# A change to a kernel

A Trainium2 kernel in Tile for eight cores. Each change is traced through the code before it is run; then its result is given, and at the end why.

## The inputs

From the reference program:

~~~python
kernel_name = 'mk_conv_preact_d2_conv_nchw384_ac6828'
~~~

The reference program's inputs, by name, type and shape, before any split over the cores:

~~~text
x: bfloat16 [4, 384, 64, 64]
L0_conv_ln_w: bfloat16 [384]
L0_conv_ln_b: bfloat16 [384]
L0_conv_in_proj_w: bfloat16 [1536, 384]
L0_conv_conv_w: bfloat16 [768, 1, 4]
L0_conv_conv_b: bfloat16 [768]
L0_conv_x_proj_w: bfloat16 [56, 768]
L0_conv_dt_w: bfloat16 [768, 24]
L0_conv_dt_b: bfloat16 [768]
L0_conv_A_log: bfloat16 [768, 16]
L0_conv_D: bfloat16 [768]
L0_conv_out_proj_w: bfloat16 [384, 768]
L1_conv_qkv_w: bfloat16 [1152, 384]
L1_conv_proj_w: bfloat16 [384, 384]
L1_conv_proj_b: bfloat16 [384]
~~~

## The kernel

This version passes the check below.

~~~python
from concourse import mybir
import concourse.bass as bass
from concourse.masks import make_identity
from concourse.libnrt import PhysicalAddress, get_dma_mask_from_physical, logical_to_physical_core_id
from concourse.mybir import AluOpType as Op, ActivationFunctionType as AF
BF, F16, F32 = mybir.dt.bfloat16, mybir.dt.float16, mybir.dt.float32
T = 512
NCH = 8
HALF = T // 2
GROUPS = [list(range(8))]
def input_shard_spec():
    return {
        "x": (("core_a", "core_b"), None, None, None),
        "L0_conv_dt_w": ("hbm", None),
        "L0_conv_dt_b": ("hbm",),
        "L0_conv_A_log": ("hbm", None),
        "L0_conv_D": ("hbm",),
    }
def kernel(tc, ins, outs):
    nc = tc.nc
    v, s, g, pe, sy = nc.vector, nc.scalar, nc.gpsimd, nc.tensor, nc.sync
    out = outs[0]
    xin = ins["x"]
    x_cl = xin[0].rearrange("c h w -> c (h w)")
    pid = sy.partition_id()
    half = pid % 2
    out_scr = nc.dram_tensor("out_scr", [NCH, 4, 384, 2, HALF], BF)
    r_d = nc.dram_tensor("r_d", [NCH, 4, 128], F32)
    c_scr = nc.dram_tensor("c_scr", [NCH, 16, T], F16)
    dg_d = nc.dram_tensor("dg_d", [128, 64, 128], F16)
    dg_diag = bass.AP(dg_d, 0, [[64 * 128 + 1, 128], [128, 64], [1, 1]])
    def csl(ap):
        return ap
    import contextlib
    es = contextlib.ExitStack()
    const = es.enter_context(tc.sbuf_pool(name="const", bufs=1))
    idb = const.tile([128, 128], BF, name="idb")
    idh = const.tile([128, 128], F16, name="idh")
    make_identity(nc, idb[:])
    make_identity(nc, idh[:])
    ones_h = const.tile([128, 128], F16, name="ones_h")
    g.memset(ones_h[:], 1.0)
    ones_f = const.tile([128, 128], F32, name="ones_f")
    g.memset(ones_f[:], 1.0)
    mh = const.tile([128, 1], F32, name="mh")
    g.memset(mh[:], -0.5)
    ENG = mybir.EngineType
    ind = const.tile([128, 3, 32], F32, name="ind")
    indT = const.tile([32, 3, 128], F32, name="indT")
    g.memset(ind[:], 1.0 / 12.0)
    g.memset(indT[:], 1.0)
    for i in range(3):
        g.affine_select(out=ind[:, i], in_=ind[:, i], compare_op=Op.is_ge, fill=0.0, base=128 * i, pattern=[[-12, 32]], channel_multiplier=1)
        g.affine_select(out=ind[:, i], in_=ind[:, i], compare_op=Op.is_ge, fill=0.0, base=11 - 128 * i, pattern=[[12, 32]], channel_multiplier=-1)
        g.affine_select(out=indT[:, i], in_=indT[:, i], compare_op=Op.is_ge, fill=0.0, base=128 * i, pattern=[[1, 128]], channel_multiplier=-12)
        g.affine_select(out=indT[:, i], in_=indT[:, i], compare_op=Op.is_ge, fill=0.0, base=11 - 128 * i, pattern=[[-1, 128]], channel_multiplier=12)
    x2 = const.tile([128, 3, NCH, HALF], F32, name="x2")
    yr_d = [nc.dram_tensor(f"yr{c}", [2, 128, 3, HALF], BF) for c in range(NCH - 1)]
    yr_last = const.tile([128, 2, 3, HALF], BF, name="yr_last")
    st1 = const.tile([128, 3, NCH, 2], F32, name="st1")
    str_ = const.tile([128, 2, 6], F32, name="str_")
    str0 = const.tile([128, 2, 6], F32, name="str0")
    opT = const.tile([128, 6, 384], BF, name="opT")
    qkT = const.tile([128, 3, 8, 2, 64], BF, name="qkT")
    vT = const.tile([128, 3, 384], BF, name="vT")
    pjT = const.tile([128, 3, 384], BF, name="pjT")
    pjb = const.tile([128, 3], F32, name="pjb")
    mamba = es.enter_context(contextlib.ExitStack())
    mc = mamba.enter_context(tc.sbuf_pool(name="mc", bufs=1))
    win = mc.tile([128, 3, 1152], F16, name="win")
    wbias = mc.tile([128, 9], F32, name="wbias")
    xpT = mc.tile([128, 6, 64], BF, name="xpT")
    dtT = mc.tile([24, 384], BF, name="dtT")
    cdg = mc.tile([128, 24, 128], BF, name="cdg")
    ddg = mc.tile([128, 3, 128], BF, name="ddg")
    cb = mc.tile([128, 6], F32, name="cb")
    dtb = mc.tile([128, 3], F32, name="dtb")
    Aneg = mc.tile([128, 3, 16], F32, name="Aneg")
    srep = mc.tile([128, 3, 128], F16, name="srep")
    gnp = mc.tile([128, 3, 3], F32, name="gnp")
    b0 = mc.tile([128, 1], F32, name="b0")
    halo = mc.tile([128, 6, 3], F16, name="halo")
    v.memset(halo[:], 0.0)
    carry = [mc.tile([128, 16], F32, name=f"carry{i}") for i in range(3)]
    fe = mamba.enter_context(tc.sbuf_pool(name="fe", bufs=2))
    xins, xrs = {}, {}
    def load_xin(c):
        xins[c] = fe.tile([128, 3, T], BF, name="xin", bufs=2)
        (s if c == 0 else sy).dma_start(out=xins[c][:], in_=x_cl[:, c * T:(c + 1) * T].rearrange("(i p) t -> p i t", p=128))
    def layernorm(c, ps):
        P = {}
        xin = xins.pop(c)
        def sq(k):
            if k == 0:
                P["sq"] = fe.tile([128, 3, T], F16, name="scr", bufs=1)
            s.activation(P["sq"][:, k], xin[:, k], AF.Square, scale=gnp[:, k, 1:2], bias=gnp[:, k, 2:3])
        def sums(h):
            if h == 0:
                P["p1"] = ps.tile([128, 4, 2], F32, name="pp")
            for tb in (2 * h, 2 * h + 1):
                for k in range(3):
                    pe.matmul(P["p1"][:, tb, 0:1], xin[:, k, tb * 128:(tb + 1) * 128], srep[:, k, 0:1], start=(k == 0), stop=(k == 2))
                for k in range(3):
                    pe.matmul(P["p1"][:, tb, 1:2], P["sq"][:, k, tb * 128:(tb + 1) * 128], ones_h[:, 0:1], start=(k == 0), stop=(k == 2))
        def stats():
            p1 = P.pop("p1")
            ls = P["ls"] = fe.tile([128, 3, 4], F32, name="ls")
            v.tensor_scalar(ls[:, 0], p1[:, :, 0], 1.0 / 384.0, b0[:], Op.mult, Op.add)
            v.tensor_tensor(ls[:, 0], ls[:, 0], ls[:, 0], Op.mult)
            v.scalar_tensor_tensor(ls[:, 1], p1[:, :, 1], 1.0 / 384.0, ls[:, 0], Op.mult, Op.subtract)
            v.tensor_scalar(ls[:, 1], ls[:, 1], 1e-5, None, Op.add)
            g.tensor_tensor(ls[:, 2], ls[:, 1], mh[:].to_broadcast([128, 4]), Op.pow)
        def rdiag():
            rp = fe.tile([128, 2, 4, 2], F16, name="rp")
            rb = P["ls"][:, 2].unsqueeze(2).to_broadcast([128, 4, 2])
            v.tensor_copy(rp[:, 0], rb)
            v.tensor_tensor(rp[:, 1], rb, rp[:, 0], Op.subtract)
            P["rdg"] = fe.tile([128, 8, 128], F16, name="rdg", bufs=1)
            v.tensor_tensor(
                P["rdg"][:].rearrange("p n (a b) -> p n a b", b=2),
                idh[:].rearrange("p (a b) -> p a b", b=2).unsqueeze(1).to_broadcast([128, 8, 64, 2]),
                rp[:].rearrange("p e n b -> p (e n) b").unsqueeze(2).to_broadcast([128, 8, 64, 2]), Op.mult)
        def rbc():
            P["rr"] = ps.tile([128, T], F32, name="pp")
            for tb in range(4):
                for e in range(2):
                    pe.matmul(P["rr"][:, tb * 128:(tb + 1) * 128], ones_h[:], P["rdg"][:, 4 * e + tb], start=(e == 0), stop=(e == 1))
        def rstore():
            sy.dma_start(out=r_d[c].rearrange("t p -> p t"), in_=P["ls"][:, 2])
            P["rr"] = fe.tile([128, 512], F32, name="rdg", bufs=1)
            sy.dma_start(out=P["rr"][:], in_=r_d[c].rearrange("t p -> (t p)").unsqueeze(0).to_broadcast([128, 512]))
        def xr(k):
            if k == 0:
                xrs[c] = fe.tile([128, 3, T], F16, name="xr", bufs=2)
            v.scalar_tensor_tensor(xrs[c][:, k], xin[:, k], gnp[:, k, 0:1], P["rr"][:], Op.subtract, Op.mult)
        if c >= 3:
            return [(27, lambda: sq(0)), (28, lambda: sq(1)), (29, lambda: sq(2)), (34, lambda: sums(0)), (35, lambda: sums(1)),
                    (37, stats), (38, rstore), (45, lambda: xr(0)), (46, lambda: xr(1)), (47, lambda: xr(2))]
        return [(27, lambda: sq(0)), (28, lambda: sq(1)), (29, lambda: sq(2)), (34, lambda: sums(0)), (35, lambda: sums(1)),
                (37, stats), (42, rdiag), (43, rbc), (44, lambda: xr(0)), (45, lambda: xr(1)), (46, lambda: xr(2))]
    cc = es.enter_context(tc.collective(
        replica_groups=GROUPS, shared_outs=[t[:] for t in yr_d] + [yr_last[:], str_[:], str0[:], out_scr[:]], sems=NCH + 1 + NCH + 1))
    SEM_ST = NCH
    SEM_OUT = NCH + 1
    SEM_ST0 = 2 * NCH + 1
    def arms():
        for arm in tc.SwitchCoreId([mybir.EngineType.Pool], n=128):
            rank = arm.logical % 8
            base = arm.logical - rank
            def dst(r):
                phys = logical_to_physical_core_id(base + r, 0)
                pa = PhysicalAddress.from_phys(phys)
                return dict(pid=pa.pnc, routing_id=pa.rid, dma_engine_mask=get_dma_mask_from_physical(int(arm), phys))
            yield rank, dst
    def send_stats(src, dst_tile, sem):
        for rank, dst in arms():
            b, gg = rank // 2, rank % 2
            for o in range(2):
                cc.remote_dma(dst_tile[:, gg], src, remote_sem=cc.sems[sem], **dst(2 * b + o))
        cc.wait_inc(cc.sems[sem], 32, acquire=[dst_tile[:]])
    with tc.sbuf_pool(name="ld", bufs=1) as ld, tc.psum_pool(name="ps0", bufs=2) as ps0:
        xk = ld.tile([128, 3, 2048], BF, name="xk")
        wn = ld.tile([128, 9, 384], BF, name="wn")
        smalls = ld.tile([128, 64], BF, name="smalls")
        aln = ld.tile([128, 3, 16], BF, name="aln")
        xpn = ld.tile([56, 768], BF, name="xpn")
        dtn = ld.tile([128, 3, 24], BF, name="dtn")
        cwn = ld.tile([128, 6, 4], BF, name="cwn")
        zt = ld.tile([128, 2048], F16, name="zt")
        v.memset(zt[:], 0.0)
        inw = ins["L0_conv_in_proj_w"]
        def rows3(dst, src, q=sy):
            q.dma_start(out=dst, in_=src.rearrange("(i p) c -> p i c", p=128))
        def col(dst, src, q=s):
            q.dma_start(out=dst, in_=src.rearrange("(i p) -> p i", p=128))
        def load_x(i, q):
            sy.dma_start(out=xk[:, i, q * 1024:(q + 1) * 1024], in_=x_cl[i * 128:(i + 1) * 128, bass.ds(half * 2048 + q * 1024, 1024)])
        col(smalls[:, 12:15], ins["L0_conv_ln_w"][:])
        load_xin(0)
        col(smalls[:, 15:18], ins["L0_conv_ln_b"][:])
        for i in range(3):
            load_x(i, 0)
        rows3(wn[:, 0:3], inw[bass.ds(half * 384, 384), :])
        for i in range(3):
            load_x(i, 1)
        rows3(wn[:, 3:6], inw[bass.ds(384 - half * 384, 384), :])
        rows3(wn[:, 6:9], inw[bass.ds(768 + half * 384, 384), :])
        cbv = ins["L0_conv_conv_b"]
        col(smalls[:, 0:3], cbv[bass.ds(half * 384, 384)], sy)
        col(smalls[:, 3:6], cbv[bass.ds(384 - half * 384, 384)], sy)
        cw = ins["L0_conv_conv_w"].rearrange("d o k -> d (o k)")
        rows3(cwn[:, 0:3], cw[bass.ds(half * 384, 384), :])
        rows3(cwn[:, 3:6], cw[bass.ds(384 - half * 384, 384), :])
        xpw = ins["L0_conv_x_proj_w"]
        sy.dma_start(out=xpn[:, 0:384], in_=xpw[:, bass.ds(half * 384, 384)])
        sy.dma_start(out=xpn[:, 384:768], in_=xpw[:, bass.ds(384 - half * 384, 384)])
        load_xin(1)
        rows3(aln[:], ins["L0_conv_A_log"][:, :])
        rows3(dtn[:], ins["L0_conv_dt_w"][:, :])
        col(smalls[:, 6:9], ins["L0_conv_dt_b"][:], sy)
        col(smalls[:, 9:12], ins["L0_conv_D"][:], sy)
        col(smalls[:, 18:21], ins["L1_conv_proj_b"][:], sy)
        for ng in range(4):
            sy.dma_start(out=dg_d[:, ng * 16:(ng + 1) * 16].rearrange("p a b -> p (a b)"), in_=zt[:])
        sm = ld.tile([128, 21], F32, name="sm")
        wT = ld.tile([128, 3, 1152], BF, name="wT")
        lnrep = ld.tile([128, 3, 128], BF, name="lnrep")
        meanb = ld.tile([128, 1152], F32, name="meanb")
        wc = ld.tile([128, 3, 1152], F32, name="wc")
        mv = ld.tile([128, 3, 2], F32, name="mv")
        bs = ld.tile([128, 2, 4, 6], F32, name="bs")
        msq = ld.tile([128, 2], F32, name="msq")
        junk = ld.tile([128, 1024], BF, name="junk")
        acc = ld.tile([128, 2, 2], F32, name="acc")
        gs = ld.tile([32, 4], F32, name="gs")
        def wtrans(j, engs):
            for k in range(3):
                pt = ps0.tile([128, 512], BF, name="pt")
                for q in range(3):
                    pe.transpose(pt[:, q * 128:(q + 1) * 128], wn[:, 3 * j + q, k * 128:(k + 1) * 128], idb[:])
                (s.copy if engs[k] == "s" else v.tensor_copy)(wT[:, k, j * 384:(j + 1) * 384], pt[:, 0:384])
        def wmean(j):
            pm = ps0.tile([128, 512], F32, name="pm")
            for k in range(3):
                pe.matmul(pm[:, 0:384], lnrep[:, k], wT[:, k, j * 384:(j + 1) * 384], start=(k == 0), stop=(k == 2))
            s.mul(meanb[:, j * 384:(j + 1) * 384], pm[:, 0:384], 1.0 / 384.0)
        def warm(n):
            pw = ps0.tile([128, 512], F32, name="pm")
            for _ in range(n):
                pe.matmul(pw[:], zt[:, 0:128], zt[:, 0:512], start=True, stop=True)
        def half_stats(q):
            for i in range(2):
                for w in (2 * q, 2 * q + 1):
                    v.bn_stats(bs[:, i, w], xk[:, i, w * 512:(w + 1) * 512])
            s.activation(junk[:], xk[:, 2, q * 1024:(q + 1) * 1024], AF.Copy, accum_out=acc[:, q, 0:1])
            s.activation(junk[:], xk[:, 2, q * 1024:(q + 1) * 1024], AF.Square, accum_out=acc[:, q, 1:2])
        def wcenter(k):
            v.scalar_tensor_tensor(wc[:, k], wT[:, k], sm[:, 12 + k:13 + k], meanb[:], Op.mult, Op.subtract)
        with tc.manual_schedule(engines={ENG.PE, ENG.DVE, ENG.Activation, ENG.Pool}):
            v.tensor_copy(sm[:, 12:15], smalls[:, 12:15])
            for k in range(3):
                v.tensor_scalar(lnrep[:, k], ones_h[:], sm[:, 12 + k:13 + k], None, Op.mult)
            v.memset(xpT[:], 0.0)
            g.memset(qkT[:], 0.0)
            half_stats(0)
            wtrans(0, "vsv")
            wmean(0)
            half_stats(1)
            for i in range(2):
                v.bn_aggr(mv[:, i], bs[:, i].rearrange("p a b -> p (a b)"))
            v.tensor_tensor(msq[:], mv[:, 0:2, 0], mv[:, 0:2, 0], Op.mult)
            v.tensor_tensor(mv[:, 0:2, 1], mv[:, 0:2, 1], msq[:], Op.add)
            v.tensor_reduce(out=mv[:, 2], in_=acc[:].rearrange("p a b -> p b a"), axis=mybir.AxisListType.X, op=Op.add)
            v.tensor_scalar(mv[:, 2], mv[:, 2], 1.0 / 2048.0, None, Op.mult)
            send_stats(mv[:].rearrange("p i f -> p (i f)"), str0, SEM_ST0)
            wtrans(1, "svs")
            wmean(1)
            pg = ps0.tile([128, 512], F32, name="pm")
            for n in range(6):
                i, h = n // 2, n % 2
                pe.matmul(pg[0:32, 0:2], ind[:, i], str0[:, h, 2 * i:2 * i + 2], start=(n == 0), stop=(n == 5))
            v.tensor_scalar(gs[:, 0:2], pg[0:32, 0:2], 0.5, None, Op.mult)
            v.tensor_tensor(gs[:, 2:3], gs[:, 0:1], gs[:, 0:1], Op.mult)
            v.tensor_tensor(gs[:, 1:2], gs[:, 1:2], gs[:, 2:3], Op.subtract)
            v.tensor_scalar(gs[:, 1:2], gs[:, 1:2], 1e-5, None, Op.add)
            g.tensor_tensor(gs[:, 1:2], gs[:, 1:2], mh[0:32, 0:1], Op.pow)
            v.scalar_tensor_tensor(gs[:, 2:3], gs[:, 0:1], -1.0, gs[:, 1:2], Op.mult, Op.mult)
            wtrans(2, "sss")
            pg2 = ps0.tile([128, 512], F32, name="pm")
            for i in range(3):
                pe.matmul(pg2[:, 4 * i:4 * i + 3], indT[:, i], gs[:, 0:3], start=True, stop=True)
            v.tensor_copy(gnp[:], pg2[:, 0:12].rearrange("p (i f) -> p i f", f=4)[:, :, 0:3])
            for k in range(3):
                v.tensor_scalar(srep[:, k], ones_h[:], gnp[:, k, 1:2], None, Op.mult)
            wmean(2)
            wcenter(0)
            pb0 = ps0.tile([128, 512], F32, name="pm")
            for k in range(3):
                pe.matmul(pb0[:, 0:1], ones_f[:], gnp[:, k, 2:3], start=(k == 0), stop=(k == 2))
            v.tensor_scalar(b0[:], pb0[:, 0:1], 1.0 / 384.0, None, Op.mult)
            ln0 = [f for _, f in layernorm(0, ps0)]
            for f in ln0[:3]:
                f()
            wcenter(1)
            ln0[3]()
            ln0[4]()
            ln0[5]()
            pb = ps0.tile([128, 512], F32, name="pm")
            for j in range(9):
                for k in range(3):
                    pe.matmul(pb[:, j:j + 1], wT[:, k, j * 128:(j + 1) * 128], smalls[:, 15 + k:16 + k], start=(k == 0), stop=(k == 2))
            v.tensor_copy(wbias[:], pb[:, 0:9])
            pt = ps0.tile([128, 512], BF, name="pt")
            for k in range(6):
                pe.transpose(pt[:, k * 64:k * 64 + 56], xpn[:, k * 128:(k + 1) * 128], idb[0:56, 0:56])
            ptv = pt[:, 0:384].rearrange("p (k e) -> p k e", e=64)
            v.tensor_copy(xpT[:, :, 0:24], ptv[:, :, 0:24])
            v.tensor_copy(xpT[:, :, 48:64], ptv[:, :, 24:40])
            v.tensor_copy(xpT[:, :, 32:48], ptv[:, :, 40:56])
            pt = ps0.tile([128, 512], BF, name="pt")
            for i in range(3):
                pe.transpose(pt[0:24, i * 128:(i + 1) * 128], dtn[:, i], idb[:])
            v.tensor_copy(dtT[:], pt[0:24, 0:384])
            v.tensor_copy(cb[:], smalls[:, 0:6])
            v.tensor_copy(dtb[:], smalls[:, 6:9])
            v.tensor_copy(pjb[:], smalls[:, 18:21])
            wcenter(2)
            s.mul(win[:, 1], wc[:, 1], gnp[:, 1, 1:2])
            s.mul(win[:, 2], wc[:, 2], gnp[:, 2, 1:2])
            warm(6)
            ln0[6]()
            ln0[7]()
            warm(4)
            v.tensor_scalar(win[:, 0], wc[:, 0], gnp[:, 0, 1:2], None, Op.mult)
            for f in ln0[8:]:
                f()
            g.tensor_tensor(cdg[:], idb[:].unsqueeze(1).to_broadcast([128, 24, 128]), cwn[:].rearrange("p j k -> p (j k)").unsqueeze(2).to_broadcast([128, 24, 128]), Op.mult)
            g.tensor_tensor(ddg[:], idb[:].unsqueeze(1).to_broadcast([128, 3, 128]), smalls[:, 9:12].unsqueeze(2).to_broadcast([128, 3, 128]), Op.mult)
            s.activation(Aneg[:], aln[:], AF.Exp)
            v.tensor_scalar(Aneg[:], Aneg[:], -1.0, None, Op.mult)
    wk = mamba.enter_context(tc.sbuf_pool(name="wk", bufs=2))
    psb = mamba.enter_context(tc.psum_pool(name="psb", bufs=3))
    psy = mamba.enter_context(tc.psum_pool(name="psy", bufs=1))
    psp = mamba.enter_context(tc.psum_pool(name="psp", bufs=4))
    for i in range(3):
        g.memset(carry[i][:], 0.0)
    NA = 4
    NB = 2
    def front(c, R):
        P = {}
        ev = []
        def at(k):
            def deco(f):
                ev.append((k, f))
                return f
            return deco
        def open_xb():
            P["xb"] = wk.tile([128, 6, T + 4], F16, name="xb", bufs=1)
            g.tensor_copy(P["xb"][:, :, 0:3], halo[:])
            R["xc"] = wk.tile([128, 3, T], F16, name="xco")
            P["xcx"] = wk.tile([128, 3, T], F16, name="xcx", bufs=1)
            R["sz"] = wk.tile([128, 3, T], F16, name="sz")
            P["xc"] = [R["xc"][:, k] for k in range(3)] + [P["xcx"][:, k] for k in range(3)]
        def proj(j):
            P["i", j] = pp = psp.tile([128, T], F32, name="pp")
            for k in range(3):
                pe.matmul(pp[:], win[:, k, j * 128:(j + 1) * 128], xrs[c][:, k], start=(k == 0), stop=(k == 2))
        def put_xb(j):
            s.activation(P["xb"][:, j, 3:T + 3], P.pop(("i", j))[:], AF.Identity, bias=wbias[:, j:j + 1])
        def conv(j):
            P["c", j] = pp = psp.tile([128, T], F32, name="pp")
            for k in range(4):
                pe.matmul(pp[:], cdg[:, j * 4 + k], P["xb"][:, j, k:k + T], start=(k == 0), stop=(k == 3))
        def silu_c(j):
            s.activation(P["xc"][j], P.pop(("c", j))[:], AF.Silu, bias=cb[:, j:j + 1])
        def silu_z(j):
            s.activation(R["sz"][:, j], P.pop(("i", 6 + j))[:], AF.Silu, bias=wbias[:, 6 + j:7 + j])
        def utr_j(j):
            if j == 0:
                P["u"] = fe.tile([128, 3, T], BF, name="scr", bufs=1)
                R["uT"] = wk.tile([128, 4, 384], BF, name="uT")
            v.tensor_tensor(P["u"][:, j], R["dt"][:, j], R["xc"][:, j], Op.mult)
            pt = psp.tile([128, 4, 128], BF, name="pp")
            for tb in range(4):
                pe.transpose(pt[:, tb], P["u"][:, j, tb * 128:(tb + 1) * 128], idb[:])
            return pt
        def uput_j(j, pt):
            v.tensor_copy(R["uT"][:, :, j * 128:(j + 1) * 128], pt[:])
        at(0)(open_xb)
        for j in range(6):
            at(j)(lambda j=j: proj(j))
            at(j + 1)(lambda j=j: put_xb(j))
        for j in range(4):
            at(7 + j)(lambda j=j: conv(j))
        @at(9)
        def put_halo():
            g.tensor_copy(halo[:], P["xb"][:, :, T:T + 3])
        @at(11)
        def _():
            for j in range(4):
                silu_c(j)
        at(16)(lambda: conv(4))
        at(17)(lambda: conv(5))
        at(18)(lambda: proj(6))
        at(19)(lambda: proj(7))
        @at(20)
        def _():
            silu_c(4)
            silu_c(5)
            silu_z(0)
            silu_z(1)
        @at(25)
        def xproj():
            P["x"] = pp = psp.tile([128, T], F32, name="pp")
            for k in range(6):
                pe.matmul(pp[0:48], xpT[:, k, 0:48], P["xc"][k], start=(k == 0), stop=(k == 5))
        def put_dtr():
            P["dtr"] = wk.tile([24, T], F16, name="dtr", bufs=1)
            s.copy(P["dtr"][:], P["x"][0:24])
        def put_crow():
            pp = P.pop("x")
            crow = wk.tile([48, T], F16, name="crow", bufs=1)
            s.copy(crow[32:48], pp[32:48])
            sy.dma_start(out=c_scr[c], in_=crow[32:48])
        at(26)(put_dtr)
        at(26)(put_crow)
        def bmat(h):
            if h == 0:
                P["b"] = psp.tile([128, T], F32, name="pp")
            for tb in (2 * h, 2 * h + 1):
                for k in range(6):
                    pe.matmul(P["b"][:, tb * 16:tb * 16 + 16], P["xc"][k][:, tb * 128:(tb + 1) * 128], xpT[:, k, 48:64], start=(k == 0), stop=(k == 5))
        at(27)(lambda: bmat(0))
        at(28)(lambda: bmat(1))
        @at(29)
        def put_bt():
            pp = P.pop("b")
            bt = wk.tile([128, 4, 16, 2], F16, name="bt")
            R["bt"] = bt
            if c > 0:
                b1 = bt[:].rearrange("p g n b -> p (g n b)")[:, 0:64]
                s.copy(b1.rearrange("p (a t n) -> p t a n", a=4, t=4), pp[:, 0:64].rearrange("p (t a n) -> p t a n", t=4, a=4))
                sy.dma_start(out=dg_diag, in_=b1.unsqueeze(2))
                return
            for tb in range(4):
                v.tensor_copy(bt[:, :, tb * 4:tb * 4 + 4], pp[:, tb * 16:tb * 16 + 16].rearrange("p (a n) -> p a n", a=4).unsqueeze(3).to_broadcast([128, 4, 4, 2]))
        at(29)(lambda: proj(8))
        @at(30)
        def dtmm():
            for j in range(3):
                P["d", j] = pp = psp.tile([128, T], F32, name="pp")
                pe.matmul(pp[:], dtT[:, j * 128:(j + 1) * 128], P["dtr"][:], start=True, stop=True)
        at(32)(lambda: silu_z(2))
        @at(32)
        def softplus():
            dt = wk.tile([128, 3, T], F32, name="dt")
            for j in range(3):
                s.activation(dt[:, j], P.pop(("d", j))[:], AF.Softplus, bias=dtb[:, j:j + 1])
            R["dt"] = dt
        def umul(j):
            if j == 0:
                P["u"] = fe.tile([128, 3, T], BF, name="scr", bufs=1)
            g.tensor_tensor(P["u"][:, j], R["dt"][:, j], R["xc"][:, j], Op.mult)
        for j in range(3):
            at(37 + (j + 1) // 2)(lambda j=j: umul(j))
        def utr(h):
            if h == 0:
                P["uT"] = wk.tile([128, 4, 384], BF, name="uT")
            P["t", h] = pt = psp.tile([128, 2, 384], BF, name="pp")
            for q in range(2):
                for j in range(3):
                    tb = 2 * h + q
                    pe.transpose(pt[:, q, j * 128:(j + 1) * 128], P["u"][:, j, tb * 128:(tb + 1) * 128], idb[:])
        def uput(h):
            s.copy(P["uT"][:, 2 * h:2 * h + 2], P.pop(("t", h))[:])
            if h == 1:
                R["uT"] = P["uT"]
        at(44)(lambda: utr(0))
        at(45)(lambda: utr(1))
        at(45)(lambda: uput(0))
        at(46)(lambda: uput(1))
        if c == 0:
            open_xb()
            ln1 = [f for _, f in layernorm(1, psp)]
            for w in "L0 L1 L2 P0 P1 p0 P2 p1 L3 L4 P3 p2 L5 C0 p3 P4 s0 C1 p4 P5 s1 C2 L6 p5 L7 s2 C3 s3 C4 L8 L9 La C5 s4 P6 s5 P7 z0 X z1 P8 D z2 W".split():
                j = int(w[1], 16) if len(w) > 1 else 0
                {"P": lambda: proj(j), "p": lambda: put_xb(j), "C": lambda: conv(j), "s": lambda: silu_c(j), "z": lambda: silu_z(j),
                 "X": xproj, "D": put_dtr, "W": put_crow, "L": lambda: ln1[j]()}[w[0]]()
            put_halo()
            dtmm()
            softplus()
            bmat(0)
            bmat(1)
            put_bt()
            pt = utr_j(0)
            load_group(0, 0)
            uput_j(0, pt)
            late = []
            for j in (1, 2):
                def tr(j=j):
                    P["pt", j] = utr_j(j)
                late += [(2 * j, tr), (2 * j + 1, lambda j=j: uput_j(j, P.pop(("pt", j))))]
            for ng in (1, 2, 3):
                late.append((3 * ng - 3, lambda ng=ng: load_group(0, ng)))
            return late
        return sorted(ev, key=lambda e: e[0])
    def load_group(c, ng):
        R = Rs[c]
        t_ = wk.tile([128, 16, 128], F16, name=f"dg{ng}", bufs=1)
        if c == 0:
            v.tensor_tensor(
                t_[:].rearrange("p n (a b) -> p n a b", b=2),
                idh[:].rearrange("p (a b) -> p a b", b=2).unsqueeze(1).to_broadcast([128, 16, 64, 2]),
                R["bt"][:, ng].unsqueeze(2).to_broadcast([128, 16, 64, 2]), Op.mult)
        else:
            sy.dma_start(out=t_[:], in_=dg_d[:, ng * 16:(ng + 1) * 16])
        R["dg"][ng] = t_
        t_ = wk.tile([128, 4, T], F16, name=f"Cb{ng}", bufs=1)
        sy.dma_start(out=t_[:], in_=c_scr[c, 4 * ng:4 * ng + 4].unsqueeze(0).to_broadcast([128, 4, T]))
        R["Cb"][ng] = t_
    opw, qkw = ins["L0_conv_out_proj_w"], ins["L1_conv_qkv_w"]
    pieces = [opw[:, 0:384], opw[:, 384:768], qkw[0:384], qkw[384:768], qkw[768:1152], ins["L1_conv_proj_w"][:, :]]
    def weights(w, k0, k1):
        P = {}
        def load():
            P["w"] = wk.tile([128, 3, 384], BF, name="yr", bufs=1)
            sy.dma_start(out=P["w"][:], in_=pieces[w].rearrange("(i p) c -> p i c", p=128))
        def tr(k):
            P[k] = pt = psp.tile([128, 384], BF, name="pp")
            for o in range(3):
                pe.transpose(pt[:, o * 128:(o + 1) * 128], P["w"][:, o, k * 128:(k + 1) * 128], idb[:])
        def put(k):
            pt = P.pop(k)
            if w < 2:
                s.copy(opT[:, 3 * w + k], pt[:])
            elif w < 4:
                s.copy(qkT[:, k, 4 * (w - 2):4 * (w - 2) + 4, :, 0:48], pt[:].rearrange("p (a b d) -> p a b d", a=4, b=2))
            elif w == 4:
                s.copy(vT[:, k], pt[:])
            else:
                s.copy(pjT[:, k], pt[:])
        ev = [(k0, load)]
        for k in range(3):
            ev += [(k1 + k, lambda k=k: tr(k)), (k1 + 1 + k, lambda k=k: put(k))]
        return ev
    def outproj(c):
        P = {}
        def load():
            if c < NCH - 1:
                P["yr"] = wk.tile([128, 2, 3, HALF], BF, name="yr", bufs=1)
                sy.dma_start(out=P["yr"][:], in_=yr_d[c][:].rearrange("g p i t -> p g i t"))
            else:
                P["yr"] = yr_last
            P["xo"] = wk.tile([128, 3, HALF], BF, name="xo", bufs=1)
            sy.dma_start(out=P["xo"][:], in_=x_cl[:, c * T:(c + 1) * T][:, bass.ds(half * HALF, HALF)].rearrange("(i p) t -> p i t", p=128))
        def mm(o):
            P[o] = pp = psp.tile([128, T], F32, name="pp")
            for k in range(6):
                pe.matmul(pp[:, 0:HALF], opT[:, k, o * 128:(o + 1) * 128], P["yr"][:, k // 3, k % 3], start=(k == 0), stop=(k == 5 and c == NCH - 1))
            if c < NCH - 1:
                pe.matmul(pp[:, 0:HALF], idb[:], P["xo"][:, o], start=False, stop=True)
        def res(o):
            if c < NCH - 1:
                s.activation(x2[:, o, c], P.pop(o)[:, 0:HALF], AF.Identity, accum_out=st1[:, o, c, 0:1])
                return
            v.scalar_tensor_tensor(x2[:, o, c], P.pop(o)[:, 0:HALF], 1.0, P["xo"][:, o], Op.mult, Op.add, accum_out=st1[:, o, c, 0:1])
        def sqr(o):
            jk = wk.tile([128, HALF], BF, name="jk")
            s.activation(jk[:], x2[:, o, c], AF.Square, accum_out=st1[:, o, c, 1:2])
        ev = [(21, load)]
        for o in range(3):
            ev += [(36 + 2 * o, lambda o=o: mm(o)), (38 + 2 * o, lambda o=o: res(o)), (40 + 2 * o, lambda o=o: sqr(o))]
        return sorted(ev, key=lambda e: e[0])
    def send_y(c, yh):
        for rank, dst in arms():
            b, gg = rank // 2, rank % 2
            for o in range(2):
                cc.remote_dma(yr_d[c][gg] if c < NCH - 1 else yr_last[:, gg], yh[:, o], remote_sem=cc.sems[c], **dst(2 * b + o))
        cc.wait_inc(cc.sems[c], 32, acquire=[yr_d[c][:] if c < NCH - 1 else yr_last[:]])
    steps = [(c, i, n) for c in range(NCH) for i in range(3) for n in range(16)]
    NS = len(steps)
    Rs = [dict(fill=False, dg=[None] * 4, Cb=[None] * 4) for _ in range(NCH)]
    abuf, bbuf, hbuf, hcb, pyb, yhb = {}, {}, {}, {}, {}, {}
    def emit_a(t):
        c, i, n = steps[t]
        a = wk.tile([128, T], F32, name="a", bufs=9)
        s.activation(a[:], Rs[c]["dt"][:, i], AF.Exp, scale=Aneg[:, i, n:n + 1])
        abuf[t] = a
    def emit_b(t):
        c, i, n = steps[t]
        R = Rs[c]
        pb = psb.tile([128, T], F32, name="pb")
        for tb in range(4):
            pe.matmul(pb[:, tb * 128:(tb + 1) * 128], R["uT"][:, tb, i * 128:(i + 1) * 128], R["dg"][n // 4][:, tb * 4 + n % 4], start=True, stop=True)
        bbuf[t] = pb
    def emit_scan(t):
        c, i, n = steps[t]
        if n % 4 == 0:
            hbuf[t // 4] = wk.tile([128, 4, T], BF, name="h", bufs=4)
        h = hbuf[t // 4]
        v.tensor_tensor_scan(h[:, n % 4], abuf.pop(t)[:], bbuf.pop(t)[:], carry[i][:, n:n + 1], Op.mult, Op.add)
        if n % 4 == 3:
            ng = n // 4
            hc = wk.tile([128, 4, T], BF, name="hc", bufs=3)
            g.tensor_copy(carry[i][:, ng * 4:ng * 4 + 4], h[:, :, T - 1])
            (v if t == NS - 1 else g).tensor_tensor(hc[:], h[:], Rs[c]["Cb"][ng][:], Op.mult)
            hcb[t // 4] = hc
    def emit_y(grp):
        c, i, n = steps[4 * grp]
        if n == 0:
            pyb[c, i] = psy.tile([128, T], F32, name="py")
            pe.matmul(pyb[c, i][:], ddg[:, i], Rs[c]["xc"][:, i], start=True, stop=False)
        hc = hcb.pop(grp)
        for q in range(4):
            pe.matmul(pyb[c, i][:], idb[:], hc[:, q], start=False, stop=(n == 12 and q == 3))
    def emit_yh(c, i):
        if i == 0:
            yhb[c] = wk.tile([128, 2, 3, HALF], BF, name="yh", bufs=1)
        v.tensor_tensor(yhb[c][:, :, i], pyb.pop((c, i))[:].rearrange("p (h t) -> p h t", h=2), Rs[c]["sz"][:, i].rearrange("p (h t) -> p h t", h=2), Op.mult)
        if i == 2:
            send_y(c, yhb.pop(c))
    wrhs = pjT[:].rearrange("p k c -> p (k c)")[:, 0:512]
    def keep_warm(dst, n):
        for _ in range(n):
            pe.matmul(dst, idb[:], wrhs, start=True, stop=True)
    with tc.manual_schedule(engines={ENG.PE, ENG.DVE, ENG.Activation, ENG.Pool}):
        late = front(0, Rs[0])
        ta = tb_ = 0
        todo, pend = [], []
        YLAG = 7
        LA = 8
        for t in range(NS + 16):
            if t < NS:
                c, i, n = steps[t]
                k = t % 48
                if k == 0:
                    if c + 2 < NCH:
                        load_xin(c + 2)
                    todo = (front(c + 1, Rs[c + 1]) if c + 1 < NCH else []) + (outproj(c - 1) if c else []) + (layernorm(c + 2, psp) if c + 2 < NCH else []) + (late if c == 0 else [])
                    if c < 5:
                        todo += weights(c + 1, 15, 21) if c == 0 else weights(c + 1, 1, 12)
                    if c == 0:
                        todo += weights(0, 2, 12)
                emitted = 0
                while ta < NS and (ta <= t or (emitted < 2 and ta < t + LA and "dt" in Rs[steps[ta][0]])):
                    emit_a(ta)
                    ta += 1
                    emitted += 1
                while tb_ < NS and (tb_ <= t or (tb_ <= t + NB and "uT" in Rs[steps[tb_][0]] and Rs[steps[tb_][0]]["dg"][steps[tb_][2] // 4] is not None)):
                    emit_b(tb_)
                    tb_ += 1
                emit_scan(t)
                if i == 2 and n % 4 == 3 and c + 1 < NCH:
                    pend.append((c + 1, n // 4))
                while pend and "bt" in Rs[pend[0][0]]:
                    load_group(*pend.pop(0))
                for e in [e for e in todo if e[0] == k]:
                    e[1]()
            u_ = t - YLAG
            if u_ >= 0 and u_ % 4 == 3 and u_ < NS:
                emit_y(u_ // 4)
            u_ = t - YLAG - 3
            if u_ >= 0 and u_ % 16 == 15 and u_ < NS:
                emit_yh(steps[u_][0], steps[u_][1])
            if t == NS - 10:
                pw = psp.tile([128, T], F32, name="pp")
            if t >= NS - 10 and t < NS:
                keep_warm(pw[:], 1)
            if t == NS + 2:
                keep_warm(pw[:], 2)
        keep_warm(pw[:], 10)
        for _, f in outproj(NCH - 1):
            f()
    mamba.close()
    tp = es.enter_context(tc.sbuf_pool(name="tp", bufs=2))
    t1 = es.enter_context(tc.sbuf_pool(name="t1", bufs=1))
    pq = es.enter_context(tc.psum_pool(name="pq", bufs=1))
    NV = 4
    vas = []
    for q in range(NV):
        va = t1.tile([128, 8, 49], F16, name=f"va{q}")
        g.memset(va[:, :, 48:49], 1.0)
        vas.append(va)
    prs = []
    for q in range(3):
        pr = t1.tile([128, 2, 4, 2, 64], F16, name=f"pr{q}")
        g.memset(pr[:], 0.0)
        prs.append(pr)
    st2 = t1.tile([128, 6], F32, name="st2")
    v.tensor_reduce(out=st2[:].rearrange("p (i f) -> p i f", f=2), in_=st1[:].rearrange("p i c f -> p i f c"), axis=mybir.AxisListType.X, op=Op.add)
    send_stats(st2[:], str_, SEM_ST)
    with tc.manual_schedule(engines={ENG.PE}):
        pw2 = pq.tile([128, 2, 512], F32, name="ps")
        keep_warm(pw2[:, 0], 7)
        pg = pq.tile([128, 512], F32, name="pa", bufs=3)
        for n in range(6):
            i, gg = n // 2, n % 2
            pe.matmul(pg[0:32, 0:2], ind[:, i], str_[:, gg, 2 * i:2 * i + 2], start=(n == 0), stop=(n == 5))
        keep_warm(pw2[:, 0], 8)
        gs = t1.tile([32, 4], F32, name="gs")
        v.tensor_scalar(gs[:, 0:2], pg[0:32, 0:2], 1.0 / 4096.0, None, Op.mult)
        v.tensor_tensor(gs[:, 2:3], gs[:, 0:1], gs[:, 0:1], Op.mult)
        v.tensor_tensor(gs[:, 1:2], gs[:, 1:2], gs[:, 2:3], Op.subtract)
        v.tensor_scalar(gs[:, 1:2], gs[:, 1:2], 1e-5, None, Op.add)
        g.tensor_tensor(gs[:, 1:2], gs[:, 1:2], mh[0:32, 0:1], Op.pow)
        v.scalar_tensor_tensor(gs[:, 2:3], gs[:, 0:1], -1.0, gs[:, 1:2], Op.mult, Op.mult)
        pg2 = pq.tile([128, 512], F32, name="pa", bufs=3)
        for i in range(3):
            pe.matmul(pg2[:, 4 * i:4 * i + 3], indT[:, i], gs[:, 0:3], start=True, stop=True)
        keep_warm(pw2[:, 0], 2)
        gn2 = t1.tile([128, 3, 3], F32, name="gn2")
        v.tensor_copy(gn2[:], pg2[:, 0:12].rearrange("p (i f) -> p i f", f=4)[:, :, 0:3])
    scale = 48 ** -0.5
    NT = 2 * NCH
    ots, x2n, qkb, onb, pvb, scb, prb, ptb, obb = {}, {}, {}, {}, {}, {}, {}, {}, {}
    def em_x2n(c):
        x2n[c] = t1.tile([128, 3, HALF], F16, name=f"x2n{c}")
        for k in range(3):
            if c < 1:
                v.tensor_scalar(x2n[c][:, k], x2[:, k, c], gn2[:, k, 0:1], gn2[:, k, 1:2], Op.subtract, Op.mult)
            else:
                s.activation(x2n[c][:, k], x2[:, k, c], AF.Identity, scale=gn2[:, k, 1:2], bias=gn2[:, k, 2:3])
    def em_qk(c, part):
        if part == 0:
            qkb[c] = tp.tile([128, 8, HALF], F16, name="qk", bufs=2)
        for mp in (2 * part, 2 * part + 1):
            pp = pq.tile([128, 2, HALF], F32, name="pa", bufs=3)
            for w in range(2):
                for k in range(3):
                    pe.matmul(pp[:, w], qkT[:, k, 2 * mp + w].rearrange("p a b -> p (a b)"), x2n[c][:, k], start=(k == 0), stop=(k == 2))
            (s.copy if mp < 3 else v.tensor_copy)(qkb[c][:, 2 * mp:2 * mp + 2], pp[:])
    def em_v(t):
        c, o = t // 2, (t % 2) * 128
        pv = pq.tile([128, 384], F32, name="pa", bufs=3)
        for k in range(3):
            pe.matmul(pv[:], x2n[c][:, k, o:o + 128], vT[:, k], start=(k == 0), stop=(k == 2))
        s.copy(vas[t % NV][:, :, 0:48], pv[:].rearrange("p (a d) -> p a d", d=48))
    def em_scores(t):
        c, o = t // 2, (t % 2) * 128
        qk = qkb[c]
        mx = tp.tile([128, 2, 4], F32, name="mx")
        sc = tp.tile([128, 2, 4, 64], F32, name="sc")
        ps = pq.tile([128, 2, 512], F32, name="ps")
        psv = ps[:, :, 0:256].rearrange("p r (a k) -> p r a k", a=4)
        for par in range(2):
            r0 = par * 64
            for a in range(4):
                for e in range(2):
                    cs = slice(o + e * 64, o + e * 64 + 64)
                    pe.matmul(psv[e * 64:(e + 1) * 64, par, a], qk[r0:r0 + 48, a, cs], qk[r0:r0 + 48, 4 + a, cs], start=True, stop=True)
        v.tensor_reduce(out=mx[:], in_=psv, axis=mybir.AxisListType.X, op=Op.max)
        v.tensor_tensor(sc[:], psv, mx[:].unsqueeze(3).to_broadcast([128, 2, 4, 64]), Op.subtract)
        scb[t] = sc
    def em_exp(t):
        sc = scb.pop(t)
        for e in range(2):
            rs = slice(e * 64, (e + 1) * 64)
            s.activation(prs[t % 3][rs, :, :, e], sc[rs], AF.Exp, scale=scale)
    def em_tp(t):
        pr = prs[t % 3]
        ptp = pq.tile([128, 8, 128], F16, name="pt")
        for hd in range(8):
            pe.transpose(ptp[:, hd], pr[:, hd % 2, hd // 2].rearrange("p e k -> p (e k)"), idh[:])
        ptb[t] = tp.tile([128, 8, 128], F16, name="pT")
        v.tensor_copy(ptb[t][:], ptp[:])
    def em_pv(t):
        pT = ptb.pop(t)
        va = vas[t % NV]
        ob = tp.tile([128, 8, 48], F16, name="ob")
        po = pq.tile([128, 8, 49], F32, name="po")
        for hd in range(8):
            pe.matmul(po[:, hd], pT[:, hd], va[:, hd], start=True, stop=True)
        rs_ = tp.tile([128, 8, 1], F32, name="rs")
        v.reciprocal(rs_[:], po[:, :, 48:49])
        v.tensor_tensor(ob[:], po[:, :, 0:48], rs_[:].to_broadcast([128, 8, 48]), Op.mult)
        obb[t] = ob
    def em_ot(t):
        obf = obb.pop(t)[:].rearrange("p a d -> p (a d)")
        if t % 2 == 0:
            onb[t // 2] = tp.tile([128, 3, HALF], F16, name="on")
        pot = pq.tile([128, 3, 128], F16, name="pot")
        for k in range(3):
            pe.transpose(pot[:, k], obf[:, k * 128:(k + 1) * 128], idh[:])
        s.copy(onb[t // 2][:, :, (t % 2) * 128:(t % 2) * 128 + 128], pot[:])
    def em_proj(c):
        on = onb.pop(c)
        ot = ots[c] = t1.tile([128, 3, HALF], BF, name=f"ot{c}")
        pps = [pq.tile([128, 2, HALF], F32, name="pa", bufs=3) for _ in range(2)]
        for o in range(3):
            pp = pps[o // 2][:, o % 2]
            for k in range(3):
                pe.matmul(pp, pjT[:, k, o * 128:(o + 1) * 128], on[:, k], start=(k == 0), stop=(k == 2))
        for o in range(3):
            pp = pps[o // 2][:, o % 2]
            v.scalar_tensor_tensor(ot[:, o], pp, pjb[:, o:o + 1], x2[:, o, c], Op.add, Op.add)
        for rank, dst in arms():
            if rank:
                cc.remote_dma(out_scr[c, rank // 2, :, rank % 2].rearrange("(i p) t -> p i t", p=128), ot[:], remote_sem=cc.sems[SEM_OUT + c], **dst(0))
            else:
                cc.wait_inc(cc.sems[SEM_OUT + c], 80, acquire=[out_scr[c]])
    with tc.manual_schedule(engines={ENG.PE, ENG.DVE, ENG.Activation, ENG.Pool}):
        em_x2n(0)
        em_x2n(1)
        em_qk(0, 0)
        em_qk(0, 1)
        for t in range(NT + 3):
            if t < NT:
                em_scores(t)
            if 0 <= t - 1 < NT:
                em_tp(t - 1)
            if t < NT and t // 2 + 1 < NCH:
                em_qk(t // 2 + 1, t % 2)
            if t < NT:
                em_exp(t)
            if t % 2 == 0 and t >= 4:
                em_proj(t // 2 - 2)
            if 0 <= t - 2 < NT:
                em_ot(t - 2)
            if t < NT:
                em_v(t)
            if t % 2 == 0 and t // 2 + 2 < NCH:
                em_x2n(t // 2 + 2)
            if 0 <= t - 1 < NT:
                em_pv(t - 1)
    ov = out[:, :, :, :].rearrange("b i h w -> (b i) (h w)")
    for arm in tc.Switch({mybir.EngineType.SP: pid}, 8):
        if arm == 0:
            for c in range(NCH):
                sy.dma_start(out=ov[0:384, c * T:c * T + HALF].rearrange("(i p) t -> p i t", p=128), in_=ots[c][:])
                sy.dma_start(out=ov[384:1536, c * T:(c + 1) * T], in_=out_scr[c, 1:4].rearrange("b i h t -> (b i) (h t)"))
                sy.dma_start(out=ov[0:384, c * T + HALF:(c + 1) * T], in_=out_scr[c, 0, :, 1])
    es.close()
~~~

## The check

Each version is built for the chip and then run in the instruction-level simulator with its race detector on. The run must end, and the outputs must be finite and agree with the reference within bounds. A version can fail by a data race, a semaphore race, a deadlock, NaN or inf, wrong values, a read of memory that it has not written, or a refusal by the build. The simulator fills memory that was never written with NaN and refuses most reads of bytes that still belong to an earlier tile. Tile gives a tile its slot at its first write; tiles of one tag take their slots in the order in which the code first writes them, while other ready work may be reordered; a deadlock over slots is found when the kernel is built. The race detector takes semaphore waits and drains, with what follows from them, as order. Queue order serves between TensorE's matmuls and transposes, except in the row-tile case below; on another engine it does not order a compute instruction's write after an earlier compute instruction's read, whatever the distance. It also counts as data races, when nothing orders them, two engines on one PSUM bank and 32-partition quadrant, reads included; two matmuls from different row tiles of one tiling mode into one bank and quadrant; and two Pool instructions in which different Q7 cores both read or both write the same 16 partitions, the cores being counted from each operand's start partition. A wait on an engine's compute instruction covers its earlier compute instructions. Most reads of SBUF or PSUM bytes last written under another tensor's name are refused, padding included.

## Change 1, to the kernel above

~~~diff
--- before.py
+++ after.py
@@ -108,8 +108,7 @@
             v.tensor_scalar(ls[:, 0], p1[:, :, 0], 1.0 / 384.0, b0[:], Op.mult, Op.add)
             v.tensor_tensor(ls[:, 0], ls[:, 0], ls[:, 0], Op.mult)
             v.scalar_tensor_tensor(ls[:, 1], p1[:, :, 1], 1.0 / 384.0, ls[:, 0], Op.mult, Op.subtract)
-            v.tensor_scalar(ls[:, 1], ls[:, 1], 1e-5, None, Op.add)
-            g.tensor_tensor(ls[:, 2], ls[:, 1], mh[:].to_broadcast([128, 4]), Op.pow)
+            g.tensor_scalar(ls[:, 2], ls[:, 1], 1e-5, -0.5, Op.add, Op.pow)
         def rdiag():
             rp = fe.tile([128, 2, 4, 2], F16, name="rp")
             rb = P["ls"][:, 2].unsqueeze(2).to_broadcast([128, 4, 2])
@@ -681,8 +680,7 @@
         v.tensor_scalar(gs[:, 0:2], pg[0:32, 0:2], 1.0 / 4096.0, None, Op.mult)
         v.tensor_tensor(gs[:, 2:3], gs[:, 0:1], gs[:, 0:1], Op.mult)
         v.tensor_tensor(gs[:, 1:2], gs[:, 1:2], gs[:, 2:3], Op.subtract)
-        v.tensor_scalar(gs[:, 1:2], gs[:, 1:2], 1e-5, None, Op.add)
-        g.tensor_tensor(gs[:, 1:2], gs[:, 1:2], mh[0:32, 0:1], Op.pow)
+        g.tensor_scalar(gs[:, 1:2], gs[:, 1:2], 1e-5, -0.5, Op.add, Op.pow)
         v.scalar_tensor_tensor(gs[:, 2:3], gs[:, 0:1], -1.0, gs[:, 1:2], Op.mult, Op.mult)
         pg2 = pq.tile([128, 512], F32, name="pa", bufs=3)
         for i in range(3):
~~~

### Trace

1. The diff has two hunks.
   - Hunk 1, `stats()` in `layernorm`: the DVE add of 1e-5 into `ls[:, 1]` and the Pool `pow` with `mh[:].to_broadcast([128, 4])` become one `g.tensor_scalar(ls[:, 2], ls[:, 1], 1e-5, -0.5, Op.add, Op.pow)`. It touches tile `ls` ([128, 3, 4] F32, tag `ls`, pool `fe`, two slots).
   - Hunk 2, tail statistics: the same fusion, in place on `gs[:, 1:2]` ([32, 4] F32, pool `t1`).
   - No tag, bank, semaphore constant or shape changes.

2. Hunk 1, arithmetic. Row 1 of `ls` is written by `v.scalar_tensor_tensor(ls[:, 1], p1[:, :, 1], 1.0 / 384.0, ls[:, 0], Op.mult, Op.subtract)`, which gives E[z^2] - mean^2, the variance. The old pair stored var + 1e-5 in row 1 and raised it to -0.5 in row 2. The new form takes scalar 1e-5 with `Op.add` first, then -0.5 with `Op.pow`, so row 2 = (var + 1e-5)^-0.5. The argument order matches the working call `v.tensor_scalar(ls[:, 0], p1[:, :, 0], 1.0 / 384.0, b0[:], Op.mult, Op.add)`: scalar, scalar, op, op. Had the ops been swapped, the values would be wrong; they are not.

3. Does anything read row 1 after `stats`, now that it lacks the epsilon? `rdiag` reads `P["ls"][:, 2]`, `rstore` stores `P["ls"][:, 2]`, and `rbc` and `xr` use `rdg` and `rr`. Row 1 has no later reader.

4. Order in hunk 1. The producer is DVE and the consumer is now Pool directly. The old consumer was also Pool, reading row 1 after a DVE write. Tile tracks read-after-write on the tile and emits the semaphore wait, and a wait on the subtract covers DVE's earlier instructions. First trip (c = 0, called as `ln0[5]()`), a middle one (c = 4) and the last (c = 7) differ only in what reads row 2: `rdiag` on DVE for c < 3, the `sy` DMA from c = 3. Both are tracked reads of a Pool output. Slots: c = 0, 1, 2 use slots 0, 1, 0; c = 2's first write is still the DVE write of `ls[:, 0]`, which is unchanged, so allocation order stands. Removing one DVE instruction from a manual order removes an edge and adds none backwards, so no cycle appears.

5. Legality of the Pool operands. `ls` is in SBUF, so the Trainium skill's bar on GpSimd touching PSUM (PSUM Partial Sum Buffer) does not apply; the reads of `p1` stay on DVE. Input and output start at partition 0 with 128 partitions, so each Q7 core reads and writes its own 16. Both scalars are immediates, which the skill's VectorE page describes as fp32 constants; F32 data needs no cast.
   Is `pow` accepted in the scalar form on Pool? The passing code shows Pool `pow` only through `g.tensor_tensor`. The Trainium skill does not say which ALU ops each Pool form accepts. This stays as a residual risk of refusal, unproved.

6. Hunk 2, arithmetic. `gs[:, 0:2]` is the scaled copy of `pg`; column 2 is mean^2; column 1 becomes E - mean^2 on DVE. The new Pool instruction writes (var + 1e-5)^-0.5 over column 1. The next line, `v.scalar_tensor_tensor(gs[:, 2:3], gs[:, 0:1], -1.0, gs[:, 1:2], Op.mult, Op.mult)`, forms -mean * rstd from it, as before, and `indT[:, i], gs[:, 0:3]` broadcasts the three columns.

7. In-place hazard in hunk 2: one element per partition, input and output at the same address, elementwise, 32 partitions, so cores 0 and 1 handle their own. The old `pow` was equally exact in its overlap. The DVE-to-Pool and Pool-to-DVE waits are generated by Tile.

8. Remaining use of `mh`. The load phase keeps `g.tensor_tensor(gs[:, 1:2], gs[:, 1:2], mh[0:32, 0:1], Op.pow)`, so `mh`, written by `g.memset(mh[:], -0.5)`, still has a reader and its slot is untouched. NaN requires var + 1e-5 below zero; the sum is formed before the power exactly as in the old pair, so that exposure does not grow.

9. Weighing. Values, ordering, slots and memory rules close on printed lines. The riskiest new access is the Pool write of `ls[:, 2]` taken straight from DVE's `ls[:, 1]`; it closes by the tracked dependency on `v.scalar_tensor_tensor(ls[:, 1], ...)`. The only open point is whether the builder takes `pow` as second op of a Pool scalar instruction, and no printed line shows a refusal. The forecast is a pass, with a build refusal as the alternative.

Verdict before the run: it passes the check (chance of passing: 70 in 100).

### Result

The version was refused by the build.

~~~text
AssertionError: tensor_scalar on nc.gpsimd: op0=add and op1=pow must each be one of bypass, add, subtract, mult, max, min, is_equal, is_gt, is_ge, is_le, is_lt, the Pool engine's TENSOR_SCALAR op set (neuron-cc: NCC_IXCG966 "Instruction engine check failed (Pool)"; a bit-vector op pair is a Vector-engine-only form there, NCC_IBIR766). not_equal and the bit-vector ops run on nc.vector.tensor_scalar; divide, pow, mod and abs_max on neither engine's tensor_scalar
~~~

## Why change 1 failed

Another version passed the same check. Against the failing version:

~~~diff
--- before.py
+++ after.py
@@ -108,7 +108,8 @@
             v.tensor_scalar(ls[:, 0], p1[:, :, 0], 1.0 / 384.0, b0[:], Op.mult, Op.add)
             v.tensor_tensor(ls[:, 0], ls[:, 0], ls[:, 0], Op.mult)
             v.scalar_tensor_tensor(ls[:, 1], p1[:, :, 1], 1.0 / 384.0, ls[:, 0], Op.mult, Op.subtract)
-            g.tensor_scalar(ls[:, 2], ls[:, 1], 1e-5, -0.5, Op.add, Op.pow)
+            v.tensor_scalar(ls[:, 1], ls[:, 1], 1e-5, None, Op.add)
+            g.tensor_tensor(ls[:, 2], ls[:, 1], mh[:].to_broadcast([128, 4]), Op.pow)
         def rdiag():
             rp = fe.tile([128, 2, 4, 2], F16, name="rp")
             rb = P["ls"][:, 2].unsqueeze(2).to_broadcast([128, 4, 2])
@@ -578,11 +579,16 @@
             hbuf[t // 4] = wk.tile([128, 4, T], BF, name="h", bufs=4)
         h = hbuf[t // 4]
         v.tensor_tensor_scan(h[:, n % 4], abuf.pop(t)[:], bbuf.pop(t)[:], carry[i][:, n:n + 1], Op.mult, Op.add)
+        if t >= NS - 4:
+            if t == NS - 4:
+                hcb[t // 4] = wk.tile([128, 4, T], BF, name="hc", bufs=3)
+            (v if t == NS - 1 else g).tensor_tensor(hcb[t // 4][:, n % 4], h[:, n % 4], Rs[c]["Cb"][n // 4][:, n % 4], Op.mult)
+            return
         if n % 4 == 3:
             ng = n // 4
             hc = wk.tile([128, 4, T], BF, name="hc", bufs=3)
             g.tensor_copy(carry[i][:, ng * 4:ng * 4 + 4], h[:, :, T - 1])
-            (v if t == NS - 1 else g).tensor_tensor(hc[:], h[:], Rs[c]["Cb"][ng][:], Op.mult)
+            g.tensor_tensor(hc[:], h[:], Rs[c]["Cb"][ng][:], Op.mult)
             hcb[t // 4] = hc
     def emit_y(grp):
         c, i, n = steps[4 * grp]
@@ -680,7 +686,8 @@
         v.tensor_scalar(gs[:, 0:2], pg[0:32, 0:2], 1.0 / 4096.0, None, Op.mult)
         v.tensor_tensor(gs[:, 2:3], gs[:, 0:1], gs[:, 0:1], Op.mult)
         v.tensor_tensor(gs[:, 1:2], gs[:, 1:2], gs[:, 2:3], Op.subtract)
-        g.tensor_scalar(gs[:, 1:2], gs[:, 1:2], 1e-5, -0.5, Op.add, Op.pow)
+        v.tensor_scalar(gs[:, 1:2], gs[:, 1:2], 1e-5, None, Op.add)
+        g.tensor_tensor(gs[:, 1:2], gs[:, 1:2], mh[0:32, 0:1], Op.pow)
         v.scalar_tensor_tensor(gs[:, 2:3], gs[:, 0:1], -1.0, gs[:, 1:2], Op.mult, Op.mult)
         pg2 = pq.tile([128, 512], F32, name="pa", bufs=3)
         for i in range(3):
~~~

The build stops on the form of the instruction, before any schedule or value matters. Change 1 puts `Op.pow` as the second op of a Pool scalar instruction: `g.tensor_scalar(ls[:, 2], ls[:, 1], 1e-5, -0.5, Op.add, Op.pow)` in `stats()`, and `g.tensor_scalar(gs[:, 1:2], gs[:, 1:2], 1e-5, -0.5, Op.add, Op.pow)` in the tail statistics. The message says op0 and op1 must each come from a list of eleven: bypass, add, subtract, mult, max, min and five comparisons. `add` is on it and `pow` is not. Its text, "op0=add and op1=pow", fits both lines; likely the first one built, inside `layernorm(0, ps0)`, raised it.

The deciding rule comes from the message; no skill page lists the ops that each Pool form takes. The message also says `pow` runs on neither engine's `tensor_scalar`, so moving the fused line to `v` would be refused too.

Hunks 1 and 3 cure both sites. They put back the DVE add of 1e-5 and `g.tensor_tensor(..., Op.pow)` with the exponent read from `mh`, a tile filled by `g.memset(mh[:], -0.5)`. That is the form which the passing kernel builds with; the illegal instruction is gone, not hidden.

On a chip. The build refuses this version, so no program exists and nothing reaches a chip.

The trace in hindsight. Step 5 met the deciding question, "Is `pow` accepted in the scalar form on Pool?", and left it as "a residual risk of refusal, unproved". Step 9 then made a pass of it because "no printed line shows a refusal", which treats missing evidence as permission.

The printed code held a strong hint, though not the list itself. At three places the kernel raised to a constant -0.5 through a memory operand, keeping a whole tile `mh` for it, with a separate DVE add just before. Every use of `Op.pow` in the kernel before the change was a Pool `tensor_tensor`, and no `tensor_scalar` there used it on either engine. That roundabout form is what a refused scalar form would leave behind. The exact op set first appears in the message.

Step 7's "equally exact in its overlap" is loosely worded but harmless. Steps 2 to 4, 6 and 8 hold against the code: the arithmetic, the lack of a later reader of `ls[:, 1]`, and the remaining use of `mh`. No second fault was named.

To carry over. When a change moves an ALU op into another instruction form, check that op against that form on that engine: here `pow` builds in Pool's `tensor_tensor` but in neither engine's `tensor_scalar`. A constant held in a tile only to be an operand of such an op is a reason to suspect that the immediate form is refused.
